# Placement of the node batches in the edge pipelines, and their order against the deferred preparation work in the first convolution

A Trainium2 kernel in Tile, reviewed for correctness before it was run.

## The reference

~~~python
import numpy as np
import jax
import jax.numpy as jnp
def _softmax(x, axis=-1):
    return jax.nn.softmax(x, axis=axis)
def _gelu(x):
    return jax.nn.gelu(x, approximate=True)
def _silu(x):
    return jax.nn.silu(x)
def _sigmoid(x):
    return jax.nn.sigmoid(x)
def _layernorm(x, axis=-1, eps=1e-05):
    m = jnp.mean(x, axis=axis, keepdims=True)
    v = jnp.var(x, axis=axis, keepdims=True)
    return (x - m) / jnp.sqrt(v + eps)
def _scatter_add(tgt, idx, src, axis=0):
    return tgt.at[idx].add(src)
def _segment_sum(src, seg, n):
    return jax.ops.segment_sum(src, seg, n)
kernel_name = 'mk_gnn_preln_d1_gnn_r8_674e66'
def setup_inputs(seed: int=0):
    np.random.seed(seed)
    _w = jnp.asarray
    def _rec_inputs():
        import jax
        import jax.numpy as jnp
        _gk = jax.random.key(seed)
        x = -0.0004942 + 1 * jax.random.normal(jax.random.fold_in(_gk, 1), (6250, 128), jnp.float32)
        src = jax.random.randint(jax.random.fold_in(_gk, 2), (200000,), 0, 6250, jnp.int32)
        dst = jnp.minimum((6250 * jax.random.uniform(jax.random.fold_in(_gk, 3), (200000,)) ** 2.0).astype(jnp.int32), 49999)
        _o = jnp.argsort(dst, stable=True)
        src = src[_o]
        dst = dst[_o]
        edge_attr_4 = 0.00132558 + 1.00026 * jax.random.normal(jax.random.fold_in(_gk, 12), (200000, 4), jnp.float32)
        return (x, src, dst, edge_attr_4)
    x, src, dst, edge_attr_4 = _rec_inputs()
    def _L0_gnn_setup():
        import jax, jax.numpy as jnp
        import numpy as np
        N, E, D, H, HD, TD, ED, G = (3750, 60000, 128, 8, 16, 512, 4, 8)
        def group_norm(x, gamma, beta, num_groups=G, eps=1e-05):
            n, c = x.shape
            xr = x.reshape(n, num_groups, c // num_groups)
            mu = xr.mean(-1, keepdims=True)
            var = ((xr - mu) ** 2).mean(-1, keepdims=True)
            xn = (xr - mu) * jax.lax.rsqrt(var + eps)
            return xn.reshape(n, c) * gamma + beta
        def mesh_conv(x, src, dst, ea, w1, b1, g, bt, w2, b2):
            m = jnp.concatenate([x[dst], x[src], ea], axis=-1) @ w1 + b1
            m = jax.nn.silu(group_norm(m, g, bt))
            m = m @ w2 + b2
            n = x.shape[0]
            out = jax.ops.segment_sum(m, dst, num_segments=n)
            cnt = jax.ops.segment_sum(jnp.ones((dst.shape[0],), m.dtype), dst, num_segments=n)
            return out / jnp.clip(cnt, 1.0)[:, None]
        key = jax.random.key(seed)
        ks = jax.random.split(key, 32)
        inp = {}
        inp['x'] = jax.random.normal(ks[0], (N, D), jnp.float32)
        inp['edge_src'] = jax.random.randint(ks[1], (E,), 0, N, jnp.int32)
        inp['edge_dst'] = jax.random.randint(ks[2], (E,), 0, N, jnp.int32)
        inp['edge_attr'] = jax.random.normal(ks[3], (E, ED), jnp.float32)
        inp['t_emb'] = jax.random.normal(ks[4], (TD,), jnp.float32)
        s = 0.02
        inp['c1_w1'] = jax.random.normal(ks[5], (2 * D + ED, D)) * s
        inp['c1_b1'] = jnp.zeros((D,))
        inp['c1_g'] = jnp.ones((D,))
        inp['c1_bt'] = jnp.zeros((D,))
        inp['c1_w2'] = jax.random.normal(ks[6], (D, D)) * s
        inp['c1_b2'] = jnp.zeros((D,))
        inp['c2_w1'] = jax.random.normal(ks[7], (2 * D + ED, D)) * s
        inp['c2_b1'] = jnp.zeros((D,))
        inp['c2_g'] = jnp.ones((D,))
        inp['c2_bt'] = jnp.zeros((D,))
        inp['c2_w2'] = jax.random.normal(ks[8], (D, D)) * s
        inp['c2_b2'] = jnp.zeros((D,))
        inp['tm_w'] = jax.random.normal(ks[9], (TD, D)) * s
        inp['tm_b'] = jnp.zeros((D,))
        inp['n1_g'] = jnp.ones((D,))
        inp['n1_b'] = jnp.zeros((D,))
        inp['n2_g'] = jnp.ones((D,))
        inp['n2_b'] = jnp.zeros((D,))
        inp['qw'] = jax.random.normal(ks[10], (D, D)) * s
        inp['qb'] = jnp.zeros((D,))
        inp['kw'] = jax.random.normal(ks[11], (D, D)) * s
        inp['kb'] = jnp.zeros((D,))
        inp['vw'] = jax.random.normal(ks[12], (D, D)) * s
        inp['vb'] = jnp.zeros((D,))
        inp['ew'] = jax.random.normal(ks[13], (ED, H)) * s
        inp['eb'] = jnp.zeros((H,))
        inp['ow'] = jax.random.normal(ks[14], (D, D)) * s
        inp['ob'] = jnp.zeros((D,))
        inp['an_g'] = jnp.ones((D,))
        inp['an_b'] = jnp.zeros((D,))
        return inp
    _L0_gnn_all = _L0_gnn_setup()
    _L0_gnn_in = {k: v for k, v in _L0_gnn_all.items() if k in ('t_emb', 'c1_w1', 'c1_b1', 'c1_g', 'c1_bt', 'c1_w2', 'c1_b2', 'c2_w1', 'c2_b1', 'c2_g', 'c2_bt', 'c2_w2', 'c2_b2', 'tm_w', 'tm_b', 'n1_g', 'n1_b', 'n2_g', 'n2_b', 'qw', 'qb', 'kw', 'kb', 'vw', 'vb', 'ew', 'eb', 'ow', 'ob', 'an_g', 'an_b')}
    del _L0_gnn_all
    return {'x': x, 'src': src, 'dst': dst, 'edge_attr_4': edge_attr_4, 'L0_gnn_t_emb': _L0_gnn_in['t_emb'], 'L0_gnn_c1_w1': _L0_gnn_in['c1_w1'], 'L0_gnn_c1_b1': _L0_gnn_in['c1_b1'], 'L0_gnn_c1_g': _L0_gnn_in['c1_g'], 'L0_gnn_c1_bt': _L0_gnn_in['c1_bt'], 'L0_gnn_c1_w2': _L0_gnn_in['c1_w2'], 'L0_gnn_c1_b2': _L0_gnn_in['c1_b2'], 'L0_gnn_c2_w1': _L0_gnn_in['c2_w1'], 'L0_gnn_c2_b1': _L0_gnn_in['c2_b1'], 'L0_gnn_c2_g': _L0_gnn_in['c2_g'], 'L0_gnn_c2_bt': _L0_gnn_in['c2_bt'], 'L0_gnn_c2_w2': _L0_gnn_in['c2_w2'], 'L0_gnn_c2_b2': _L0_gnn_in['c2_b2'], 'L0_gnn_tm_w': _L0_gnn_in['tm_w'], 'L0_gnn_tm_b': _L0_gnn_in['tm_b'], 'L0_gnn_n1_g': _L0_gnn_in['n1_g'], 'L0_gnn_n1_b': _L0_gnn_in['n1_b'], 'L0_gnn_n2_g': _L0_gnn_in['n2_g'], 'L0_gnn_n2_b': _L0_gnn_in['n2_b'], 'L0_gnn_qw': _L0_gnn_in['qw'], 'L0_gnn_qb': _L0_gnn_in['qb'], 'L0_gnn_kw': _L0_gnn_in['kw'], 'L0_gnn_kb': _L0_gnn_in['kb'], 'L0_gnn_vw': _L0_gnn_in['vw'], 'L0_gnn_vb': _L0_gnn_in['vb'], 'L0_gnn_ew': _L0_gnn_in['ew'], 'L0_gnn_eb': _L0_gnn_in['eb'], 'L0_gnn_ow': _L0_gnn_in['ow'], 'L0_gnn_ob': _L0_gnn_in['ob'], 'L0_gnn_an_g': _L0_gnn_in['an_g'], 'L0_gnn_an_b': _L0_gnn_in['an_b']}
def reference(x, src, dst, edge_attr_4, L0_gnn_t_emb, L0_gnn_c1_w1, L0_gnn_c1_b1, L0_gnn_c1_g, L0_gnn_c1_bt, L0_gnn_c1_w2, L0_gnn_c1_b2, L0_gnn_c2_w1, L0_gnn_c2_b1, L0_gnn_c2_g, L0_gnn_c2_bt, L0_gnn_c2_w2, L0_gnn_c2_b2, L0_gnn_tm_w, L0_gnn_tm_b, L0_gnn_n1_g, L0_gnn_n1_b, L0_gnn_n2_g, L0_gnn_n2_b, L0_gnn_qw, L0_gnn_qb, L0_gnn_kw, L0_gnn_kb, L0_gnn_vw, L0_gnn_vb, L0_gnn_ew, L0_gnn_eb, L0_gnn_ow, L0_gnn_ob, L0_gnn_an_g, L0_gnn_an_b):
    import jax
    import jax.numpy as jnp
    def _L0_gnn_ref(x, edge_src, edge_dst, edge_attr, t_emb, c1_w1, c1_b1, c1_g, c1_bt, c1_w2, c1_b2, c2_w1, c2_b1, c2_g, c2_bt, c2_w2, c2_b2, tm_w, tm_b, n1_g, n1_b, n2_g, n2_b, qw, qb, kw, kb, vw, vb, ew, eb, ow, ob, an_g, an_b):
        import jax, jax.numpy as jnp
        import numpy as np
        N, E, D, H, HD, TD, ED, G = (3750, 60000, 128, 8, 16, 512, 4, 8)
        def group_norm(x, gamma, beta, num_groups=G, eps=1e-05):
            n, c = x.shape
            xr = x.reshape(n, num_groups, c // num_groups)
            mu = xr.mean(-1, keepdims=True)
            var = ((xr - mu) ** 2).mean(-1, keepdims=True)
            xn = (xr - mu) * jax.lax.rsqrt(var + eps)
            return xn.reshape(n, c) * gamma + beta
        def mesh_conv(x, src, dst, ea, w1, b1, g, bt, w2, b2):
            m = jnp.concatenate([x[dst], x[src], ea], axis=-1) @ w1 + b1
            m = jax.nn.silu(group_norm(m, g, bt))
            m = m @ w2 + b2
            n = x.shape[0]
            out = jax.ops.segment_sum(m, dst, num_segments=n)
            cnt = jax.ops.segment_sum(jnp.ones((dst.shape[0],), m.dtype), dst, num_segments=n)
            return out / jnp.clip(cnt, 1.0)[:, None]
        src, dst = (edge_src, edge_dst)
        n = x.shape[0]
        h = mesh_conv(x, src, dst, edge_attr, c1_w1, c1_b1, c1_g, c1_bt, c1_w2, c1_b2)
        h = jax.nn.silu(group_norm(h, n1_g, n1_b))
        h = h + (jax.nn.silu(t_emb) @ tm_w + tm_b)
        h = mesh_conv(h, src, dst, edge_attr, c2_w1, c2_b1, c2_g, c2_bt, c2_w2, c2_b2)
        h = jax.nn.silu(group_norm(h, n2_g, n2_b))
        h = h + x
        q = (h @ qw + qb).reshape(n, H, HD)
        k = (h @ kw + kb).reshape(n, H, HD)
        v = (h @ vw + vb).reshape(n, H, HD)
        scale = HD ** (-0.5)
        logits = (q[dst] * k[src]).sum(-1) * scale + (edge_attr @ ew + eb)
        amax = jax.ops.segment_max(logits, dst, num_segments=n)
        pe = jnp.exp(logits - amax[dst])
        ssum = jax.ops.segment_sum(pe, dst, num_segments=n)
        w = pe / jnp.clip(ssum[dst], 1e-06)
        o = jax.ops.segment_sum(w[:, :, None] * v[src], dst, num_segments=n)
        o = o.reshape(n, D) @ ow + ob
        o = group_norm(o, an_g, an_b)
        return h + o
    h = jnp.maximum(_layernorm(x, axis=-1), 0.0)
    x = x + _L0_gnn_ref(h, src, dst, edge_attr_4, L0_gnn_t_emb, L0_gnn_c1_w1, L0_gnn_c1_b1, L0_gnn_c1_g, L0_gnn_c1_bt, L0_gnn_c1_w2, L0_gnn_c1_b2, L0_gnn_c2_w1, L0_gnn_c2_b1, L0_gnn_c2_g, L0_gnn_c2_bt, L0_gnn_c2_w2, L0_gnn_c2_b2, L0_gnn_tm_w, L0_gnn_tm_b, L0_gnn_n1_g, L0_gnn_n1_b, L0_gnn_n2_g, L0_gnn_n2_b, L0_gnn_qw, L0_gnn_qb, L0_gnn_kw, L0_gnn_kb, L0_gnn_vw, L0_gnn_vb, L0_gnn_ew, L0_gnn_eb, L0_gnn_ow, L0_gnn_ob, L0_gnn_an_g, L0_gnn_an_b)
    return x
_drawn_inputs = setup_inputs
def setup_inputs(seed=0):
    import zlib
    import numpy as np
    out = dict(_drawn_inputs(seed))
    spreads = {'L0_gnn_c1_b1': (0.0, 0.1),
     'L0_gnn_c1_g': (1.0, 0.2),
     'L0_gnn_c1_bt': (0.0, 0.481),
     'L0_gnn_c1_b2': (0.0, 0.1),
     'L0_gnn_c2_b1': (0.0, 0.1),
     'L0_gnn_c2_g': (1.0, 0.2),
     'L0_gnn_c2_bt': (0.0, 0.303),
     'L0_gnn_c2_b2': (0.0, 0.1),
     'L0_gnn_tm_b': (0.0, 0.1),
     'L0_gnn_n1_g': (1.0, 0.2),
     'L0_gnn_n1_b': (0.0, 0.34),
     'L0_gnn_n2_g': (1.0, 0.2),
     'L0_gnn_n2_b': (0.0, 0.1),
     'L0_gnn_qb': (0.0, 0.8),
     'L0_gnn_kb': (0.0, 2.0),
     'L0_gnn_vb': (0.0, 0.1),
     'L0_gnn_eb': (0.0, 2.0),
     'L0_gnn_ob': (0.0, 0.1),
     'L0_gnn_an_g': (1.0, 0.2),
     'L0_gnn_an_b': (0.0, 0.1)}
    factors = {'edge_attr_4': 4.46, 'L0_gnn_qw': 8.0, 'L0_gnn_kw': 8.0, 'L0_gnn_ew': 8.0}
    for name, (base, spread) in spreads.items():
        noise = np.random.default_rng([zlib.crc32(name.encode()), seed]).standard_normal(out[name].shape)
        drawn = base * np.exp(spread * noise) if base else spread * noise
        out[name] = jnp.asarray(drawn.astype(out[name].dtype))
    for name, factor in factors.items():
        out[name] = (out[name] * factor).astype(out[name].dtype)
    return out
~~~

## The kernel before

This version deadlocked:

~~~text
DeadlockException: Deadlock detected!
Tile nd_2986 (needed by I-2988, InstMatmult from kernel.py::132) is waiting for a slot of tag 'nd' (without tag= or offset=, a tile's tag is its name) of pool 'nd1' (bufs=1); all of that tag's slots are held by nd_2981.
Tile ohT_3088 (needed by I-3089, InstDMACopy from kernel.py::501) is waiting for a slot of tag 'ohT' (without tag= or offset=, a tile's tag is its name) of pool 'ohT1' (bufs=2); all of that tag's slots are held by ohT_2755, ohT_2922.
Tile g_3265 (needed by I-3268, InstDMACopy from kernel.py::525) is waiting for a slot of tag 'g' (without tag= or offset=, a tile's tag is its name) of pool 'gpc' (bufs=4); all of that tag's slots are held by g_2925, g_3006, g_3091, g_3170.
If the tiles on a line above must be live at the same time, raise bufs= for their tag or give some of them another tag.
  line 1201, in kernel: with tile.TileContext(nc) as tc:
~~~

Parts that the change does not touch are left out, as marked.

~~~python
from contextlib import ExitStack
import concourse.bass as bass
import concourse.tile as tile
from concourse import mybir, bass_isa
from concourse.masks import make_identity
from concourse._compat import with_exitstack
FP = mybir.dt.float32
BF = mybir.dt.bfloat16
I32 = mybir.dt.int32
AF = mybir.ActivationFunctionType
ALU = mybir.AluOpType
AX = mybir.AxisListType
DVE = mybir.EngineType.DVE
SP = mybir.EngineType.SP
ORDERED = (DVE, SP, mybir.EngineType.Activation, mybir.EngineType.PE)
STOP = object()
PSUM = bass.MemoryType.PSUM
DRAM = bass.MemoryType.DRAM
P = 128
D = 128
H = 8
HD = 16
NT = 8
CH = NT * P
REST = 4
G = 8
GC = 2
BN = 4
LG = 2
WN = 112
KE = 5
KW = WN + KE
DB = D + H
PITCH = D + 4
VK = H * (HD + 1)
KV = 2 * D
EPS = 1e-5
BIG = 1e30
PAD_DST = 1 << 20
@with_exitstack
def kernel_body(ctx: ExitStack, tc: tile.TileContext, x, src, dst, eat, w, out):
    nc = tc.nc
    N = x.shape[0]
    EW = src.shape[1]
    NCH = EW // NT
    E = EW * P
    NW = -(-N // P)
    FULL = N // P
    TAIL = N - FULL * P
    const = ctx.enter_context(tc.tile_pool(name="const", bufs=1))
    tab = ctx.enter_context(tc.tile_pool(name="tab", bufs=1))
    dram = ctx.enter_context(tc.tile_pool(name="dram", bufs=1, space=DRAM))
    gpc = ctx.enter_context(ExitStack())
    gp_conv = gpc.enter_context(tc.tile_pool(name="gpc", bufs=4))
    hpc = gpc.enter_context(tc.tile_pool(name="hpc", bufs=1))
    h0 = hpc.tile([P, NW, D], FP, name="h0")
    def by_chunk(t):
        return t.rearrange("p (c t) -> p c t", t=NT)
    ident = const.tile([P, P], FP, name="ident")
    make_identity(nc, ident)
    iota_i = const.tile([P, P], I32, name="iota_i")
    nc.gpsimd.iota(iota_i, pattern=[[1, P]], base=0, channel_multiplier=0)
    iota_pi = const.tile([P, 1], I32, name="iota_pi")
    nc.gpsimd.iota(iota_pi, pattern=[[1, 1]], base=0, channel_multiplier=1)
    iota_j = const.tile([P, P], FP, name="iota_j")
    iota_p = const.tile([P, 1], FP, name="iota_p")
    eps_t = const.tile([P, 1], FP, name="eps_t")
# ... lines 68 to 70 left out
    minus_p = const.tile([P, 1], FP, name="minus_p")
    nc.vector.tensor_scalar(minus_p, iota_p, -1.0, None, ALU.mult)
    src_i = const.tile([P, EW], I32, name="src_i")
    wab = {i: hpc.tile([P, 2 * D], FP, name=f"wab_{i}") for i in (1, 2)}
# ... lines 75 to 77 left out
    def centre(pool, t, n):
        mean = pool.tile([P, 2 * H], FP, name="mean")
# ... lines 80 to 85 left out
    def load_row(queue, name):
        v = w[name]
        rows[name] = const.tile([P, D], FP, name=f"r_{name}")
        queue.dma_start(
            out=rows[name], in_=bass.AP(tensor=v.tensor, offset=v.offset, ap=[[0, P], [1, D]]))
    def attribute_rows(pool, i):
        t = pool.tile([5, D], FP, name="wcb")
# ... lines 93 to 95 left out
    flat = tab.tile([P, (NW + 1) * VK], FP, name="flat")
    U = flat[:, :(NW + 1) * PITCH].rearrange("p (w c) -> p w c", c=PITCH)
    T = flat.rearrange("p (w h c) -> p w h c", h=H, c=HD + 1)
    cnt = tab.tile([P, 2, NW], FP, name="cnt")
    M = tab.tile([P, NW + 1, H], FP, name="M")
    nst2 = tab.tile([P, NW * H], FP, name="nst2")
    kf = tab.tile([P, 1], FP, name="kf")
    h2_d = dram.tile([NW * P, D], FP, name="h2_d")
    a_d = {i: dram.tile([(NW + 1) * P, D], FP, name=f"a_d{i}") for i in (1, 2, 3)}
    b_d = {i: dram.tile([NW * P, D], FP, name=f"b_d{i}") for i in (1, 2)}
    kv_d = dram.tile([NW * P, KV], FP, name="kv_d")
    wc_d = {i: dram.tile([KE, D], FP, name=f"wc_d{i}") for i in (1, 2)}
    web_d = dram.tile([KE, DB], FP, name="web_d")
    dwl_d = dram.tile([P, EW], FP, name="dwl_d")
    dmod_d = dram.tile([P, EW], FP, name="dmod_d")
    rel_d = dram.tile([EW, P], FP, name="rel_d")
    nbs_d = dram.tile([EW, P], BF, name="nbs_d")
    nbe_d = dram.tile([EW, P], BF, name="nbe_d")
    dm0 = const.tile([P, EW], BF, name="dm0")
    ef = const.tile([P, EW], BF, name="ef")
    mask = const.tile([P, 2, NCH], FP, name="mask")
    nm2 = const.tile([P, 2, NCH], FP, name="nm2")
    lo_i = const.tile([P, NCH], I32, name="lo_i")
    w0_i = const.tile([P, NCH], I32, name="w0_i")
    w0_f = const.tile([P, NCH], FP, name="w0_f")
    trips_i = const.tile([1, NCH], I32, name="trips_i")
    nout_i = const.tile([1, 1], I32, name="nout_i")
    NWD = max(0, (NW - 8) // BN * BN)
    fix_i = {i: const.tile([1, 2], I32, name=f"fix_i{i}") for i in (1, 3)}
# ... lines 125 to 144 left out
    with tc.tile_pool(name="node0", bufs=1) as np_, tc.tile_pool(name="prep", bufs=1) as pp, \
            tc.tile_pool(name="rot", bufs=3) as rt, tc.tile_pool(name="rows", bufs=2) as rp, \
            tc.tile_pool(name="ps_t", bufs=3, space=PSUM) as pst, \
            tc.tile_pool(name="ps_o", bufs=4, space=PSUM) as pso:
        A = h0
        if TAIL:
            nc.vector.memset(A[:, FULL, :], 0.0)
        d_i = pp.tile([P, EW], I32, name="d_i")
        prev_i = pp.tile([P, EW], I32, name="prev_i")
# ... lines 154 to 164 left out
        for n, a in enumerate(range(4 * step, FULL, step)):
            load_x(a, nc.scalar if n % 2 else nc.sync)
        if TAIL:
            nc.sync.dma_start(out=A[:TAIL, FULL, :], in_=x[FULL * P:N, :])
# ... lines 169 to 179 left out
        zeros = np_.tile([P, D], FP, name="zeros")
# ... lines 181 to 183 left out
        st0 = np_.tile([P, 3, NW], FP, name="st0")
        keep = {}
        for a in range(0, NW, 4):
# ... lines 187 to 192 left out
            sq = rt.tile([P, 4, D], FP, name="sq0")
# ... lines 194 to 199 left out
            tp = pst.tile([P, 4, P], FP, name="tp")
            for i in range(m):
                nc.tensor.transpose(tp[:, i, :], A[:, a + i, :], ident)
            tT = np_.tile([P, 4, P], FP, name=f"tT{a}")
            nc.scalar.copy(tT[:, :m, :], tp[:, :m, :])
            o = pso.tile([P, 4, P], FP, name="o")
            for i in range(m):
                nc.tensor.matmul(o[:, i, :], lhsT=tT[:, i, :], rhs=wab[1][:, D:], start=True, stop=True)
            b = rt.tile([P, 4, D], FP, name="b0")
# ... lines 209 to 211 left out
        d_f = pp.tile([P, EW], FP, name="d_f")
        nc.vector.tensor_copy(d_f, d_i)
        red = pp.tile([P, 2, NCH], FP, name="red")
        redm = pp.tile([P, 2, NCH], FP, name="redm")
        tmp = pp.tile([P, EW], FP, name="tmp")
        not_first = pp.tile([P, 1], FP, name="not_first")
# ... lines 218 to 223 left out
        nc.gpsimd.partition_all_reduce(
            redm.rearrange("p a c -> p (a c)"), red.rearrange("p a c -> p (a c)"), P, bass_isa.ReduceOp.max)
        for a, (m, tT) in keep.items():
            o = pso.tile([P, 4, P], FP, name="o")
            for i in range(m):
                nc.tensor.matmul(o[:, i, :], lhsT=tT[:, i, :], rhs=wab[1][:, :D], start=True, stop=True)
            b = rt.tile([P, 4, D], FP, name="a0")
            nc.scalar.copy(b[:, :m, :], o[:, :m, :])
            last = nc.sync.dma_start(out=by_node(a_d[1], a, m), in_=b[:, :m, :])
        low = pp.tile([P, NCH], FP, name="low")
        nc.vector.tensor_scalar(low, redm[:, 0, :], -1.0, None, ALU.mult)
        good = pp.tile([P, NCH], FP, name="good")
        nc.vector.tensor_scalar(good, redm[:, 1, :], 0.5, None, ALU.is_lt)
        rel = pp.tile([P, EW], FP, name="rel")
        nc.vector.tensor_tensor(
            by_chunk(rel), by_chunk(d_f), low[:, :, None].to_broadcast([P, NCH, NT]), ALU.subtract)
        main = pp.tile([P, EW], FP, name="main")
        nc.vector.scalar_tensor_tensor(
            by_chunk(main), by_chunk(rel), float(WN), good[:, :, None].to_broadcast([P, NCH, NT]),
            ALU.is_lt, ALU.mult)
        nc.vector.scalar_tensor_tensor(rel, rel, 1.0, main, ALU.add, ALU.mult)
        nc.vector.tensor_scalar(rel, rel, 1.0, None, ALU.subtract)
        for k in range(0, EW, 4 * P):
            for _ in to_rows(rel, rel_d, 1.0, pst.tile([P, 4, P], FP, name="tp"),
                             rp.tile([P, 4, P], FP, name="sb"), k, nc.scalar):
                pass
        nc.vector.tensor_copy(lo_i, low)
        nc.vector.tensor_scalar(w0_i, lo_i, 7, None, ALU.arith_shift_right)
        nc.vector.tensor_copy(w0_f, w0_i)
        lm_i = pp.tile([P, NCH], I32, name="lm_i")
        nc.vector.tensor_scalar(lm_i, lo_i, P - 1, None, ALU.bitwise_and)
        lm = pp.tile([P, NCH], FP, name="lm")
        nc.vector.tensor_copy(lm, lm_i)
        nc.vector.tensor_scalar(mask[:, 0, :], lm, iota_p, None, ALU.is_le)
        nc.vector.tensor_scalar(mask[:, 1, :], lm, iota_p, None, ALU.is_gt)
        dm_i = pp.tile([P, EW], I32, name="dm_i")
        nc.vector.tensor_scalar(dm_i, d_i, P - 1, None, ALU.bitwise_and)
        nc.vector.tensor_copy(tmp, dm_i)
        nc.vector.scalar_tensor_tensor(tmp, tmp, 1.0, main, ALU.add, ALU.mult)
        nc.vector.tensor_scalar(dm0, tmp, 1.0, None, ALU.subtract)
    NPK = 3
    pk = [const.tile([P, DB], FP, name=f"pk{j}") for j in range(NPK)]
    for t in pk:
        nc.vector.memset(t, 0.0)
    ones = const.tile([1, P], FP, name="ones")
    nc.vector.memset(ones, 1.0)
    temb = const.tile([P, D], FP, name="temb")
    squares = {n: const.tile([P, D], FP, name=f"w_{n}") for n in ("c1_w2", "c2_w2", "ow")}
    qkv_t = const.tile([P, 3, D], FP, name="qkv_t")
    def spread(i):
        sizes, n = ([2, 4, 6], G) if i == 3 else ([1, 1], GC)
        rest, out = NCH, []
        while rest:
            out.insert(0, min(rest, sizes.pop(0) if sizes else n))
            rest -= out[0]
        return out
    def steps_of(i):
        ends, n, lag = {}, 0, int(i == 3)
        for m in spread(i):
            ends[n + m] = list(range(n, n + m))
            n += m
        waiting, todo = [], []
        for n in range(NCH + 1 + lag):
            waiting += ends.get(n - lag, ())
            steps = min([m + lag for m in ends if m + lag > n], default=n + 1) - n
            k = -(-len(waiting) // steps)
            todo.append(waiting[:k])
            waiting = waiting[k:]
        return ends, todo
    def plan_batches(i):
        ends, todo = steps_of(i)
        out, done = [], 0
        for n, now in enumerate(todo):
            done += len(now)
            if n % 8 == (4 if i == 3 else 1) and n > 14 and n + 6 < NCH and (i == 3 or n + 5 in ends):
                out.append((n, max(done - 3, 0)))
        return out if NWD else []
    plans = {1: plan_batches(1), 3: plan_batches(3)}
    plans[2] = plans[1]
    at_i = {i: const.tile([1, max(len(plans[i]), 1)], I32, name=f"at_i{i}") for i in (1, 3)}
    for i in (1, 3):
        plans[i] = plan_batches(i)
    def deferred(dp, ps):
        def tiles(*names):
            return [dp.tile([P, EW], t, name=n) for n, t in names]
        i1, i2, f1, f2 = tiles(("i1", I32), ("i2", I32), ("f1", FP), ("f2", BF))
        def batches():
            later = dp.tile([1, NCH + 1], FP, name="later")
            zero = dp.tile([1, NCH], FP, name="zero")
            nc.vector.memset(zero, 0.0)
            nc.vector.memset(later[:, NCH:], float(NWD))
            nc.vector.tensor_tensor_scan(
                later[:, NCH - 1::-1], zero, w0_f[0:1, ::-1], float(NWD), ALU.add, ALU.min)
            yield
            nc.vector.memset(zero, float(BN))
            for i in (1, 3):
                p = plans[i]
                if not p:
                    nc.vector.memset(last[i], 0.0)
                    continue
                row = dp.tile([1, NCH], FP, name="brow")
                for j, (_, k) in enumerate(p):
                    nc.vector.tensor_copy(row[:, j:j + 1], later[:, k:k + 1])
                yield
                n = len(p)
                row2 = dp.tile([1, NCH], FP, name="brow2")
                nc.vector.tensor_tensor_scan(row2[:, :n], zero[:, :n], row[:, :n], 0.0, ALU.add, ALU.min)
                nc.vector.tensor_copy(last[i], row2[:, n - 1:n])
                nc.vector.tensor_scalar(row[:, :n], row2[:, :n], float(BN), 0.0, ALU.subtract, ALU.max)
                nc.vector.tensor_copy(at_i[i][:, :n], row[:, :n])
                yield
        def to_mend():
            for i in (1, 3):
                t = dp.tile([1, 2], FP, name="mend")
                q = dp.tile([1, 1], I32, name="mend_i")
                nc.vector.tensor_scalar(t[:, 0:1], last[i], -1.0, float(NWD + BN - 1), ALU.mult, ALU.add)
                nc.vector.tensor_copy(q, t[:, 0:1])
                nc.vector.tensor_scalar(q, q, BN.bit_length() - 1, None, ALU.arith_shift_right)
                nc.vector.tensor_copy(t[:, 0:1], q)
                nc.vector.tensor_scalar(t[:, 1:2], most, float(NWD // BN) / NCH, None, ALU.mult)
                nc.vector.tensor_tensor(t[:, 1:2], t[:, 0:1], t[:, 1:2], ALU.max)
                nc.vector.tensor_tensor(t[:, 0:1], t[:, 1:2], most, ALU.max)
                nc.vector.tensor_scalar(t[:, 0:1], t[:, 0:1], 1.0, None, ALU.min)
                nc.vector.tensor_copy(fix_i[i], t)
        last = {i: dp.tile([1, 1], FP, name=f"last{i}") for i in (1, 3)}
        most = dp.tile([1, 1], FP, name="most")
        red = dp.tile([P, NCH], FP, name="redd")
        is_end = dp.tile([P, 2], FP, name="is_end")
        row = dp.tile([1, 4, NCH], FP, name="row")
        hi_i = dp.tile([1, NCH], I32, name="hi_i")
        def bank():
            return ps.tile([P, 4, P], FP, name="nd", tag="nd")
        def as_row(t, to):
            for k in range(0, NCH, P):
                n = min(P, NCH - k)
                tp = bank()
                nc.tensor.transpose(tp[:n, 0, :], t[:, k:k + n], ident)
                yield
                col = dp.tile([P, 1], FP, name="col")
                nc.vector.tensor_reduce(col[:n], tp[:n, 0, :], AX.X, ALU.max)
                yield
                tp = bank()
                nc.tensor.transpose(tp[:1, 0, :n], col[:n], ident[:n, :n])
                yield
                nc.vector.tensor_copy(to[:, k:k + n], tp[:1, 0, :n])
                yield
        def in_rows(t, d_):
            for k in range(0, EW, 4 * P):
                yield from to_rows(t, d_, -BIG, bank(), dp.tile([P, 4, P], BF, name="sbd"), k, nc.sync)
        def weights():
# ... lines 374 to 383 left out
            web = dp.tile([5, DB], FP, name="web")
# ... lines 385 to 401 left out
        def time():
            TD = w["t_emb"].shape[0]
            KT = TD // P
            te = dp.tile([P, KT], FP, name="te")
            nc.sync.dma_start(out=te, in_=w["t_emb"].rearrange("(k p) -> p k", p=P))
            tmw = dp.tile([P, KT, D], FP, name="tmw")
# ... lines 408 to 411 left out
            teb = dp.tile([P, KT, P], FP, name="teb")
# ... lines 413 to 489 left out
    WHY = "a window of the table, by the prep above"
    def value(t, c, engine, top):
        return nc.values_load(t[0:1, c:c + 1] if isinstance(c, int) else t[0:1, bass.ds(c, 1)],
                              engines=[engine], min_val=0, max_val=top,
                              skip_runtime_bounds_check_because=WHY)
    class Chunk:
        pass
    def load_group(c, pools):
        n = min(LG, NCH - c)
        t = pools["ohT"].tile([P, LG, CH], FP, name="ohT")
# ... lines 500 to 505 left out
    def loads(c, pools, rows_d):
# ... lines 507 to 513 left out
        nc.sync.dma_start(out=k.pk[:WN, :D], in_=rows_d[bass.ds(first, WN), :])
        if c % LG == 0 and c + LG < NCH:
            load_group(c + LG, pools)
        k.ohT = pools[c // LG][:, c % LG, :]
# ... lines 518 to 522 left out
    def gather(k, g, table_d, pause=True):
# ... lines 524 to 527 left out
        with ExitStack() as es:
            if rested and pause:
                es.enter_context(tc.issue_after(rested.pop().ins))
            for t in range(NT):
# ... lines 532 to 537 left out
    def onehot(k, pools, iota):
        k.oh = pools["oh"].tile([P, NT, P], FP, name="oh")
# ... lines 540 to 547 left out
            if NWD:
                n = nc.values_load(fix_i[i][0:1, 1:2], min_val=0, max_val=NWD // BN,
                                   skip_runtime_bounds_check_because=why)
                with tc.For_i(0, n, 1) as r:
                    batch(nc.s_assert_within(NWD - BN - r * BN, 0, NWD - BN, skip_runtime_bounds_check_because=WHY))
    def leftovers(body, pools):
        why = "a count of loops, by the prep above"
        nout = nc.values_load(nout_i[0:1, 0:1], min_val=0, max_val=NCH,
                              skip_runtime_bounds_check_because=why)
        lp = pools["left"]
        with tc.For_i(0, nout, 1) as c:
            n = nc.values_load(trips_i[0:1, bass.ds(c, 1)], min_val=0, max_val=NW,
                               skip_runtime_bounds_check_because=why)
            nc.vector.tensor_copy(kf, w0_f[:, bass.ds(c, 1)])
            with tc.For_i(0, n, 1) as r:
                k = Chunk()
                k.src = lp.tile([P, NT], I32, name="l_src")
                nc.sync.dma_start(out=k.src, in_=src[:, bass.ds(c * NT, NT)])
                dw = lp.tile([P, NT], FP, name="l_dw")
                nc.sync.dma_start(out=dw, in_=dwl_d[:, bass.ds(c * NT, NT)])
                k.dm = lp.tile([P, NT], FP, name="l_dm")
                nc.sync.dma_start(out=k.dm, in_=dmod_d[:, bass.ds(c * NT, NT)])
                nc.vector.tensor_scalar(k.dm, k.dm, 1.0, None, ALU.add)
                nc.vector.scalar_tensor_tensor(k.dm, dw, kf, k.dm, ALU.is_equal, ALU.mult)
                nc.vector.tensor_scalar(k.dm, k.dm, 1.0, None, ALU.subtract)
                nc.vector.tensor_scalar(kf, kf, 1.0, None, ALU.add)
                at = nc.values_load(w0_i[0:1, bass.ds(c, 1)], engines=[DVE, SP], min_val=0,
                                    max_val=NW - 1, skip_runtime_bounds_check_because=WHY)
                k.win = nc.s_assert_within(at + r, 0, NW - 1, skip_runtime_bounds_check_because=WHY)
                k.ea = lp.tile([KE, CH], FP, name="l_ea")
                nc.sync.dma_start(out=k.ea, in_=eat[:, bass.ds(c * CH, CH)])
                body(k)
    def left_rows(k, pools, rows_d, tag, shape, bufs):
        lp = pools["left"]
        k.rows = lp.tile([P, DB], FP, name="l_rows")
        nc.vector.memset(k.rows[:, D:], 0.0)
        nc.sync.dma_start(out=k.rows[:, :D], in_=rows_d[bass.ds(k.win * P, P), :])
        onehot(k, pools, iota_j)
        k.ohf = lp.tile([P, NT, P], FP, name="l_ohf")
        per = shape[1]
        for a in range(0, NT, per):
            n = min(per, NT - a)
            tp = pools["ps"].tile(shape, FP, name="l_tp", tag=tag, bufs=bufs)
            for t in range(n):
                nc.tensor.transpose(tp[:, t, :P], k.oh[:, a + t, :], ident)
            nc.scalar.copy(k.ohf[:, a:a + n, :], tp[:, :n, :P])
    def in_order(start):
        last = {}
        for i in nc.cur_bb.bb.instructions[start:]:
            if i.engine in last:
                tc.add_manual_dep(
                    i, last[i.engine].name,
                    mybir.DependencyInfo(mybir.DependencyClass.NoSync, mybir.DependencyReason.DATA),
                    reason="in_order")
            if i.engine in ORDERED:
                last[i.engine] = i
    def pipeline(i, stage, aside=iter(())):
        start = len(nc.cur_bb.bb.instructions)
        ends, todo = steps_of(i)
        starts = {n: j for j, (n, _) in enumerate(plans[i])}
        ks, under_way = {0: stage.fetch(0)}, []
        compared(ks[0])
        stage.products(ks[0])
        for n, seconds in enumerate(todo):
            if n + 1 < NCH:
                ks[n + 1] = stage.fetch(n + 1)
            run = [ks[c] for c in ends.get(n, ())]
            stage.root(run)
            if n + 1 < NCH:
                compared(ks[n + 1])
            stage.second(run, [ks.pop(c) for c in seconds])
            if n < NCH:
                stage.first(ks[n])
            if n in starts:
                under_way.append(stage.batch(starts[n]))
            for g in list(under_way):
                if next(g, STOP) is STOP:
                    under_way.remove(g)
            if n > 4:
                next(aside, None)
            if n < NCH:
                stage.reduce(ks[n])
            if n + 1 < NCH:
                stage.products(ks[n + 1])
        stage.flush()
        for g in (*under_way, aside):
            for _ in g:
                pass
        in_order(start)
    class Nodes:
        def __init__(self, pool, bank):
            self.pool, self.bank = pool, bank
        def tile(self, m, tag, **kw):
            return self.pool.tile([P, BN, D], FP, name=f"n_{tag}", tag=tag, **kw)[:, :m, :]
        def turned(self, t, m, tag="x"):
            tp = self.bank()
            for j in range(m):
                nc.tensor.transpose(tp[:, j, :], t[:, j, :], ident)
            out = self.tile(m, tag)
            nc.scalar.copy(out, tp[:, :m, :])
            return out
        def times(self, tT, m, rhs):
            o = self.bank()
            for j in range(m):
                nc.tensor.matmul(o[:, j, :], lhsT=tT[:, j, :], rhs=rhs, start=True, stop=True)
            return o[:, :m, :]
        def plus(self, tT, m, rhs, bias):
            o = self.bank()
            for j in range(m):
                nc.tensor.matmul(o[:, j, :], lhsT=tT[:, j, :], rhs=rhs, start=True, stop=False)
                nc.tensor.matmul(o[:, j, :], lhsT=ones, rhs=rows[bias][0:1, :], start=False, stop=True)
            return o[:, :m, :]
        def squares_of(self, A, m):
            sq = self.tile(m, "x")
            nc.scalar.activation(sq, A, AF.Square)
            return sq.rearrange("p w (g c) -> p (w g) c", c=HD)
        def scaled(self, A, m, g, b):
            n = m * H
            v = A.rearrange("p w (g c) -> p (w g) c", c=HD)
            nc.vector.tensor_tensor(v, v, self.rs[:, :n, None].to_broadcast([P, n, HD]), ALU.mult)
            for r, op in ((g, ALU.mult), (b, ALU.add)):
                nc.vector.tensor_tensor(A, A, rows[r][:, None, :].to_broadcast([P, m, D]), op)
    def rows_of(table_d, w, m):
        at = bass.ds(w * P, m * P) if not isinstance(w, int) else slice(w * P, (w + m) * P)
        return table_d[at, :].rearrange("(w p) c -> p w c", p=P)
    def span(w, m):
        return bass.ds(w, m) if not isinstance(w, int) else slice(w, w + m)
    def conv_nodes(b, i, w, m, idle=0):
        at = span(w, m)
        c = b.pool.tile([P, 2, BN], FP, name="n_c")
        if i == 1:
            nc.vector.tensor_scalar(c[:, 0, :m], U[:, at, D], 1.0, None, ALU.max)
            nc.vector.tensor_scalar(c[:, 1, :m], U[:, at, D], 1.0, None, ALU.min)
            nc.vector.reciprocal(c[:, 0, :m], c[:, 0, :m])
            nc.vector.tensor_copy(cnt[:, :, at], c[:, :, :m])
        else:
            nc.vector.tensor_copy(c[:, :, :m], cnt[:, :, at])
        st = b.tile(m, "x")
        nc.vector.tensor_tensor(st, U[:, at, :D], c[:, 0, :m, None].to_broadcast([P, m, D]), ALU.mult)
        yield
        tT = b.turned(st, m)
        yield
        o = b.times(tT, m, squares[f"c{i}_w2"])
        yield
        A = b.tile(m, "A")
        for j in range(m):
            nc.vector.scalar_tensor_tensor(
                A[:, j, :], rows[f"c{i}_b2"], c[:, 1, j:j + 1], o[:, j, :], ALU.mult, ALU.add)
        sq = b.squares_of(A, m)
# ... lines 697 to 703 left out
        if i == 1:
            nc.vector.tensor_tensor(A, A, temb[:, None, :].to_broadcast([P, m, D]), ALU.add)
        else:
            nc.vector.tensor_tensor(A, A, h0[:, at, :], ALU.add)
        yield
# ... lines 709 to 714 left out
        if i == 1:
            ends = ((wab[2][:, D:], None, b_d[2]), (wab[2][:, :D], None, a_d[2]))
        else:
            ends = ((qkv_t[:, 1, :], "kb", kv_d[:, :D]), (qkv_t[:, 2, :], "vb", kv_d[:, D:]),
                    (qkv_t[:, 0, :], "qb", a_d[3]))
        for rhs, bias, d_ in ends:
            o = b.plus(tT, m, rhs, bias) if bias else b.times(tT, m, rhs)
            t = b.tile(m, "o")
            nc.scalar.copy(t, o)
            yield
            nc.sync.dma_start(out=rows_of(d_, w, m), in_=t)
    def attention_nodes(b, w, m):
        at = span(w, m)
        rec = b.pool.tile([P, BN, H], FP, name="n_rec")[:, :m, :]
        nc.vector.tensor_scalar(rec, T[:, at, :, HD], 1e-6, None, ALU.max)
        nc.vector.reciprocal(rec, rec)
        st = b.tile(m, "x")
# ... lines 732 to 734 left out
        hx = [b.pool.tile([P, BN, D], FP, name=f"n_{n}") for n in ("h2", "xr")]
        nc.sync.dma_start(out=hx[0][:, :m, :], in_=rows_of(h2_d, w, m))
        whole = m if not isinstance(w, int) else min(m, FULL - w)
        if whole > 0:
            nc.sync.dma_start(out=hx[1][:, :whole, :], in_=rows_of(x, w, whole))
# ... lines 740 to 745 left out
        A = b.tile(m, "A")
# ... lines 747 to 763 left out
    def nodes_of(b, i, w, m):
        return attention_nodes(b, w, m) if i == 3 else conv_nodes(b, i, w, m)
    def own_root(b, var, n):
        sd = b.pool.tile([P, BN * H], FP, name="n_sd")
        nc.scalar.activation(sd[:, :n], var[:, :n], AF.Sqrt, bias=eps_t, scale=1.0 / HD)
        yield
        b.rs = b.pool.tile([P, BN * H], FP, name="n_rs")
        nc.vector.reciprocal(b.rs[:, :n], sd[:, :n])
    def with_root(b, batch):
        var = b.pool.tile([P, BN * H], FP, name="n_var")
# ... lines 774 to 781 left out
    def last_nodes(i):
        with tc.tile_pool(name="lastn", bufs=1) as lp, tc.tile_pool(name="lastp", bufs=6, space=PSUM) as ps:
            n = NW - NWD
            var, sd, rs = (lp.tile([P, n * H], FP, name=f"ln_{t}") for t in ("var", "sd", "rs"))
            going = []
            for a in range(0, n, 3):
                m = min(3, n - a)
                b = Nodes(lp_of(lp, a), lambda: ps.tile([P, BN, D], FP, name="ln_ps"))
# ... lines 790 to 798 left out
    class lp_of:
        def __init__(self, pool, a):
            self.pool, self.a = pool, a
        def tile(self, shape, dtype, name, tag=None):
            rot = {} if tag not in ("x", "o") else {"bufs": 2}
            return self.pool.tile(shape, dtype, name=f"{name}_{self.a}", tag=f"{tag or name}_{self.a}", **rot)
    def conv(i):
        nc.vector.memset(U, 0.0)
        for t in pk:
            nc.sync.dma_start(out=t[WN:KW, :D], in_=wc_d[i])
        wide = D + 1 if i == 1 else D
        with ExitStack() as es:
            pool = lambda n, b, **kw: es.enter_context(tc.tile_pool(name=f"{n}{i}", bufs=b, **kw))
# ... lines 812 to 815 left out
            hs = [hp.tile([P, NT, PITCH], FP, name=f"h{j}") for j in range(GC + 2)]
# ... lines 817 to 819 left out
            cps = ps_.tile([P, 4 * D], FP, name="cps")
# ... lines 821 to 825 left out
            nodes = Nodes(np_of(np_, "A", "o"), lambda: nd.tile([P, BN, D], FP, name="nd", tag="nd"))
            side = es.enter_context(ExitStack())
            aside = iter(())
            if i == 1:
                aside = deferred(side.enter_context(tc.tile_pool(name="dp", bufs=1)), nd)
            def over_edges(r):
                return r[:, None, :].to_broadcast([P, NT, D])
            def hidden(k, terms):
                k.m = ps_.tile([P, NT, D], FP, name="m", tag="m", bufs=2)
# ... lines 835 to 838 left out
            def first(k, var, j):
                k.mt = k.h[:, :, :D]
                nc.vector.tensor_tensor(k.mt, k.m, k.g, ALU.add)
                sq = wk.tile([P, NT, D], FP, name="sq")
# ... lines 843 to 845 left out
            NV = GC * NT * H
            def deviations(n, var, also=0):
                sd = vp.tile([P, NV + BN * H], FP, name="sd")
# ... lines 849 to 857 left out
            def summed(k):
                k.u = ps_.tile([P, PITCH], FP, name="u", tag="u", bufs=2)
# ... lines 860 to 862 left out
            def by_window(k):
                k.uw = up.tile([P, 2, PITCH], FP, name="uw")
# ... lines 865 to 870 left out
            class Stage:
                sums, late, roots = [], [], False
                var, j, sd = None, 0, None
                def fetch(self, c):
                    k = loads(c, pools, a_d[i])
                    k.g = gp.tile([P, NT, D], FP, name="g")
# ... lines 877 to 881 left out
                def first(self, k):
                    if self.j == 0:
                        self.var = vp.tile([P, NV + BN * H], FP, name="var")
# ... lines 885 to 888 left out
                def root(self, run):
                    if run:
                        self.sd = deviations(len(run) * NT * H, self.var, NV + BN * H - len(run) * NT * H if self.roots else 0)
                        self.j = 0
                def second(self, run, ks):
# ... lines 894 to 907 left out
                def inverse(self, run):
                    if run:
# ... lines 910 to 913 left out
                        if self.roots:
                            nodes.rs = np_.tile([P, BN * H], FP, name="n_rs")
# ... lines 916 to 929 left out
            nodes.var = lambda: stage.var[:, NV:]
            pipeline(i, stage, aside)
            side.close()
            pools["left"] = pool("left", 1)
            wcl = pools["left"].tile([KE, D], FP, name="wcl")
            nc.sync.dma_start(out=wcl, in_=wc_d[i])
            def left(k):
                left_rows(k, pools, a_d[i], "m", [P, NT, D], 2)
                k.g = gp.tile([P, NT, D], FP, name="g")
# ... lines 939 to 941 left out
                var = vp.tile([P, NV + BN * H], FP, name="var")
# ... lines 943 to 951 left out
    class np_of:
        def __init__(self, pool, *two):
            self.pool, self.two = pool, two
        def tile(self, shape, dtype, name, tag=None):
            rot = {} if tag not in self.two else {"bufs": 2}
            return self.pool.tile(shape, dtype, name=name, tag=tag or name, **rot)
    conv(1)
# ... lines 959 to 964 left out
    with ExitStack() as es:
        pool = lambda n, b, **kw: es.enter_context(tc.tile_pool(name=f"{n}a", bufs=b, **kw))
# ... lines 967 to 969 left out
        iota = ps_.tile([P, D], FP, name="iota")
        nc.vector.tensor_copy(iota, iota_j)
        nodes = Nodes(np_of(pool("np", 1), "x"), lambda: ps_.tile([P, BN, D], FP, name="nd", tag="blk"))
        TB = 3
        def products(k, terms):
            for a in range(0, NT, TB):
                qe = ps_.tile([P, TB, DB], FP, name="qe", tag="qe", bufs=3)
# ... lines 977 to 982 left out
        def logits(k, lg):
            ebs = wk.tile([P, NT, H], FP, name="ebs")
# ... lines 985 to 989 left out
            l3 = wk.tile([P, NT, H], FP, name="l3")
# ... lines 991 to 993 left out
        def load_runs(run, bp):
            nb = {}
            for name, d_ in (("nbs", nbs_d), ("nbe", nbe_d)):
                nb[name] = bp.tile([G * H, CH], BF, name=name)
# ... lines 998 to 1002 left out
        def maxima(run, lg, nb, bp):
            n, c0 = len(run), run[0].c
            q = n * H
            fw = bp.tile([G * H, CH], FP, name="fw")
            half = CH // 2
            for a in range(2):
                lt = ps_.tile([G * H, 4, P], FP, name="lt", tag="blk")
# ... lines 1010 to 1013 left out
                nc.vector.tensor_tensor_scan(
                    fw[:q, at], nb["nbs"][:q, at], lt[:q].rearrange("p t e -> p (t e)"),
                    fw[:q, half - 1:half] if a else -BIG, ALU.add, ALU.max)
            nc.vector.tensor_tensor_scan(
                fw[:q, ::-1], nb["nbe"][:q, ::-1], fw[:q, ::-1], -BIG, ALU.add, ALU.max)
            rm = ps_.tile([P, NT, G, H], FP, name="rm", tag="blk")
# ... lines 1020 to 1022 left out
            wl = wk.tile([P, NT, G, H], FP, name="wl")
            e3 = ef[:, c0 * NT:(c0 + n) * NT].rearrange("p (c t) -> p t c", t=NT)
            nc.vector.tensor_tensor(lg[:, :, :n, :], lg[:, :, :n, :], rm[:, :, :n, :], ALU.subtract)
            pe = ps_.tile([P, NT, G, H], FP, name="pe", tag="pe")
# ... lines 1027 to 1032 left out
        def weighted(k):
            k.v = vp.tile([P, NT, VK + H + 1], FP, name="v")
# ... lines 1035 to 1039 left out
        def sums(k, wide):
            k.u = ps_.tile([P, 512], FP, name="u", tag="u", bufs=2)
# ... lines 1042 to 1044 left out
        def merge(k, m, tt, cm, n):
            mn = wk.tile([P, n, H], FP, name="mn")
            nc.vector.tensor_tensor(mn, cm, m, ALU.max)
            d = wk.tile([P, 2, n, H], FP, name="d")
# ... lines 1049 to 1053 left out
            k.be = wk.tile([P, n, H], FP, name="be")
# ... lines 1055 to 1065 left out
        def merge_late(k):
            pres = k.u[:, VK + H:VK + H + 1]
            nm = wk.tile([P, 2], FP, name="nm")
            nc.vector.scalar_tensor_tensor(
                nm, pres.to_broadcast([P, 2]), BIG, nm2[:, :, k.c], ALU.mult, ALU.add)
            cm = wk.tile([P, 2, H], FP, name="cm")
# ... lines 1072 to 1077 left out
        class Stage:
# ... lines 1079 to 1084 left out
            def fetch(self, c):
                k = loads(c, pools, a_d[3])
                k.g = gp.tile([P, NT, KV], FP, name="g")
# ... lines 1088 to 1092 left out
            def first(self, k):
                if self.j == 0:
                    self.lg = wk.tile([P, NT, G, H], FP, name="lg")
# ... lines 1096 to 1099 left out
            def root(self, run):
                if self.nb is None and self.runs:
                    self.nb = load_runs(self.runs.pop(0), self.bp)
            def second(self, run, ks):
# ... lines 1104 to 1107 left out
                for n, k in enumerate(ks):
                    mine = pieces if n == len(ks) - 1 else iter(())
                    next(mine, None)
                    onehot(k, pools, iota)
# ... lines 1112 to 1134 left out
        with tc.tile_pool(name="bpa", bufs=1) as bp, tc.tile_pool(name="ohTa", bufs=2) as pools["ohT"]:
            pipeline(3, Stage(bp))
        pools["left"] = pool("left", 1)
        webl = pools["left"].tile([KE, DB], FP, name="webl")
        nc.sync.dma_start(out=webl, in_=web_d)
        def left(k):
            lp = pools["left"]
            left_rows(k, pools, a_d[3], "qe", [P, TB, DB], 3)
            k.g = gp.tile([P, NT, KV], FP, name="g")
# ... lines 1144 to 1146 left out
            lg = lp.tile([P, NT, H], FP, name="l_lg")
            logits(k, lg)
            neg = lp.tile([P, 4, P], FP, name="l_neg")
            part = lp.tile([P, H, 2], FP, name="l_part")
            junk = lp.tile([P, 4, P], FP, name="l_junk")
            for a in range(2):
                nc.vector.tensor_scalar(neg, k.ohf[:, 4 * a:4 * a + 4, :], 1.0, BIG, ALU.subtract, ALU.mult)
                for h in range(H):
                    bc = ps_.tile([P, 4, P], FP, name="l_bc", tag="blk")
# ... lines 1156 to 1159 left out
            cm = lp.tile([P, H], FP, name="l_cm")
            nc.vector.tensor_reduce(cm, part, AX.X, ALU.max)
            me = ps_.tile([P, NT, H], FP, name="l_me", tag="pe")
# ... lines 1163 to 1166 left out
            k.pe = lp.tile([P, NT, H], FP, name="l_pe")
# ... lines 1168 to 1175 left out
_WEIGHTS = ['t_emb', 'c1_w1', 'c1_b1', 'c1_g', 'c1_bt', 'c1_w2', 'c1_b2', 'c2_w1', 'c2_b1', 'c2_g',
            'c2_bt', 'c2_w2', 'c2_b2', 'tm_w', 'tm_b', 'n1_g', 'n1_b', 'n2_g', 'n2_b', 'qw', 'qb',
            'kw', 'kb', 'vw', 'vb', 'ew', 'eb', 'ow', 'ob', 'an_g', 'an_b']
def kernel(**inputs):
# ... lines 1180 to 1194 left out
    def given(name, a):
        arrays[f"in_{name}_dram"] = a
        return nc.dram_tensor(f"in_{name}_dram", a.shape, mybir.dt.from_np(a.dtype), kind="ExternalInput").ap()
    args = [given("x", x), given("src", columns(src, 0)), given("dst", columns(dst, PAD_DST)), given("eat", eat)]
    w = {n: given(n, np.ascontiguousarray(inputs[f"L0_gnn_{n}"])) for n in _WEIGHTS}
    out = nc.dram_tensor("out_0_dram", x.shape, FP, kind="ExternalOutput").ap()
# ... lines 1201 to 1205 left out
~~~

## The change

The first convolution interleaves two kinds of side work with its edge chunks: deferred preparation (`aside`) and batches of node updates, both using the single PSUM buffer of tag `nd`. The change starts batches only after chunk 60. It also runs whatever is left of `aside` before the first batch is created, printing a line for each leftover piece. The two users of `nd` then follow each other, and the later node windows still overlap with edge work.

~~~diff
--- before.py
+++ after.py
@@ -294,9 +294,9 @@
         ends, todo = steps_of(i)
         out, done = [], 0
         for n, now in enumerate(todo):
             done += len(now)
-            if n % 8 == (4 if i == 3 else 1) and n > 14 and n + 6 < NCH and (i == 3 or n + 5 in ends):
+            if n % 8 == (4 if i == 3 else 1) and n > 60 and n + 6 < NCH and (i == 3 or n + 5 in ends):
                 out.append((n, max(done - 3, 0)))
         return out if NWD else []
     plans = {1: plan_batches(1), 3: plan_batches(3)}
     plans[2] = plans[1]
@@ -618,8 +618,10 @@
             stage.second(run, [ks.pop(c) for c in seconds])
             if n < NCH:
                 stage.first(ks[n])
             if n in starts:
+                for _ in aside:
+                    print("PIECE LEFT")
                 under_way.append(stage.batch(starts[n]))
             for g in list(under_way):
                 if next(g, STOP) is STOP:
                     under_way.remove(g)
~~~

## The check

The check is the build for the chip, then a run in the instruction-level simulator with its race detector on. The run must end, and the outputs must be finite and agree with the reference within bounds. The ways it can end:

A. it passes
B. a data race: two accesses to the same memory (SBUF, PSUM or DRAM) that nothing orders, a PSUM bank conflict among them
C. a semaphore race: a wait that different increments can meet, or an increment or clear that is not ordered with a wait and can change what the wait sees
D. deadlock or hang: instructions wait on each other for ever, whether the build finds the cycle, the simulator stops, or the run times out
E. NaN or inf turns up in an output or on the way
F. wrong values: finite, but they differ from the reference by more than the check allows
G. a read of memory that was never written or still holds another tile's data, or an access out of bounds
H. the build refuses the kernel: no space, an operand or instruction that the hardware rules do not allow, or a check of the builder such as low-precision accumulation
I. the chip stops the program with an error

## The review, before the run

**PSUM tag `nd`, the buffer that deadlocked.** Its writers are `bank()` in `deferred` and `Nodes.turned/times/plus`.
- The old report fits one picture. `nd_2981` is followed by four matmuls, which matches `times` with m=4. `nd_2986` is then first written by a matmul at line 132, in the omitted lines where `to_rows` appears to be.
- `times` yields before the `scalar_tensor_tensor` that reads `o`, so the reader comes one trip later. `in_order` fixes PE and DVE to program order. PE therefore waited at the aside transpose for a DVE read that sat behind PE work not yet issued.
- Now `for _ in aside` exhausts the iterator before `under_way.append(stage.batch(...))`. Every aside use of `nd` precedes every batch use. The later `next(aside, None)` and the final loop meet an empty iterator.
- Inside `aside`, each bank shown is read before the next is requested (`as_row`, `in_rows`). A burst of leftover pieces only needs slots released earlier in program order.
- Raising bufs looks closed off. By the Trainium skill's PSUM page there are eight 2 KiB banks. `m` takes 2×2, `cps` 1, `u` 2 and `nd` 1, which makes eight.

**Batch against batch.** Starts stay eight trips apart, on the same residues as before.
- A conv batch may run past eight pieces, so two can overlap.
- The `nd` hold across a yield that is visible is `times` to `A`. If the older batch requests `nd` in the trip where the newer one reads `o`, the newer DVE read depends only on earlier PE work. PE then waits and proceeds.
- Tag `x` appears single-buffered in conv. It is safe only if the older batch's last turned tile is consumed before the next `st`, or carries another tag. Those lines are omitted. The old build stopped at the first batches, so it proves nothing here. This place deserves the least trust.

**Plan counts.** With 200000 edges, NCH=196, NW=49 and NWD=40.
- Plan 1 and 2: n=65,73,…,185, which is 16 batches. `n+5` is even, so it is in `ends`.
- Plan 3: n=68,…,188, also 16 batches.
- `at_i` is sized from the same plan, so every column is written.

**Window coverage.** Sorted `dst` follows 6250·u².
- Conv: k=61 gives window 4, then roughly 6, 7, 9, 11, 13, 15, 17, 19, 22, 25, 28, 31, 34, 38, 40. No step exceeds BN=4 and the last value is 40.
- Attention: k=57 gives 4. Near the end it goes 33, 36, 40, again at most 4 per step.
- The ranges `[row2-4, row2)` therefore cover windows 0 to 39. The largest start is 36, equal to NWD−BN. If `last` fell short, `to_mend` would count the missing batches.

**Readiness of sums.** `done - 3` and `later` are unchanged and the first bound is now window 4, so a batch reads only windows below the first window of unmerged chunks. U is shared in order on DVE.

**Deferred results.** `at_i`, `temb`, the squares and the second-layer weights are all emitted before the first batch, a stronger order than before. `fix_i`, `nout_i`, `trips_i` and the `nbs_d`/`nbe_d` rows are used after the pipeline or in attention.

**Overlapping DRAM writes.** Consecutive batches rewrite shared windows of `a_d`, `b_d`, `kv_d` and `out`. These are tracked writes from the sync queue, and the values are equal once a window is complete. The change adds no new kind of overlap.

**Other effects.** The `print` runs at build time only. `dp` stays open until `side.close()` after the pipeline. `iter(())` serves conv 2 and attention harmlessly. Dtypes and numerics are untouched, and tracing the whole kernel already succeeded before.

**Remaining suspicion.** Conv 2, attention and the values made by the deferred pieces were never reached in the failing build. A second slot cycle or a wrong deferred value could still appear there.

Chances: A 0.66, B 0.05, C 0.01, D 0.15, E 0.02, F 0.05, G 0.03, H 0.02, I 0.01.

Forecast: A.

## The result

The version passed the check.

## Why

**Why the old order locked.** The report gives `nd1` (bufs=1) as full, with `nd_2981` holding and `nd_2986` waiting.

In the old code, trip n first ran the batches with `next(g, STOP)` and then `next(aside, None)`. If tiles and instructions share one counter, the numbers fit this order. `nd_2981` with four matmuls after it is `times` at m=4. `nd_2986`, then an `sbd` tile, then matmul I-2988 is a call in `in_rows`, which takes `bank()` and then `dp.tile(..., name="sbd")`.

So the holder comes first in code, the waiter next, and the holder's reader last, because `conv_nodes` yields between `times` and the `scalar_tensor_tensor` that reads `o`. `in_order(start)` keeps PE and DVE in code order. The waiter's matmul needed that DVE read. DVE had to pass edge work that needs PE instructions placed behind the waiter. The `ohT` and `g` lines read as loads stuck behind this cycle.

**Why it is gone.** `for _ in aside:` now empties the iterator before `under_way.append(stage.batch(starts[n]))`. Every deferred use of `nd`, readers included, precedes every batch use in code.
- In `as_row` each bank is read before the next `bank()`.
- The body of `to_rows` is left out above, and the pass covers it.
- Afterwards `next(aside, None)` and the final loop find nothing left of `aside`. Conv 2 and attention carry `iter(())`.

The old start, n=17, came after 12 deferred pieces (trips 5 to 16). The new one, n=65, comes after up to 60 (trips 5 to 64), fewer if the iterator ends sooner. Draining at some later trip, while a batch sits between `times` and its reader, would bring the old order back (not run).

**Batch against batch.** Starts are eight trips apart. Where two batches overlap, the older advances first in `list(under_way)`. A newer matmul that follows the older `o` in the same trip could repeat the pattern if the older read came a trip later. The pass shows that no such cycle arises here. The lines shown do not give the full number of pieces.

**Window coverage.** With NCH=196 and NWD=40, plan 1 drops from 22 starts (17 to 185) to 16 (65 to 185), and BN=4 needs at least 10. The first start has `done`=64 and k=61, about window 4. The last has k=181, which is clipped to 40. A much later threshold would leave windows over, and `to_mend` counts those into `fix_i`.

**Deferred values.** `at_i` is sized and filled from the same plan. Its write comes in an early deferred piece, ahead of any batch, so no batch is traced before `at_i` is written. `done - 3` is unchanged, and with the first bound at window 4 each batch here covers windows below its bound; at a smaller bound the clamp of the start to 0 would make a batch cover windows at or past it too.

**Not settled.** The two edits were run only together, so neither is shown to be enough alone. Whether "PIECE LEFT" was printed, and how often, is not shown. The cost of running leftovers in one burst is not shown either.

## On a chip

No chip run is shown, so speed and the effect of the later starts stay open. The Trainium skill's page on ScalarE's activation LUTs gives the `Sqrt` table a loose error budget, and the kernel takes its norm roots with `AF.Sqrt`. Nothing shown says whether the simulator reproduces that table's error.

## The review in hindsight

The forecast was right. The deciding step was that `for _ in aside` exhausts the iterator before `under_way.append(stage.batch(starts[n]))`, joined to the reading that `conv_nodes` yields between `times` and its DVE reader. That placed holder, waiter and reader in code order and showed that the new order has no deferred request between them. The bank count of eight explains why a second `nd` slot was not an easy way out, as far as the lines shown go. The window counts (k=61 giving window 4, sixteen starts, last value 40) also hold.

One gap is real. The review did not separate the two edits: it never counted that up to 60 deferred pieces run before trip 65 against 12 before trip 17, so it could not say what the later threshold adds to the drain. The doubt about two overlapping conv batches was fairly placed. The lines shown could not close it, and the run did.

## What to carry to other kernels

When two generators share a PSUM tag with one slot and the engines are pinned to code order, write down the holder's first write, the waiter's first write and the holder's last read in code order. If the waiter falls between the other two and the reader's engine must first pass work that depends on instructions queued behind the waiter, the build deadlocks. Finishing one user before the other starts removes that order between the two, and here the build and run then passed. When a start threshold moves, recount the batches against the windows they must cover and check that each value a batch loads is written earlier in code.
